# Masked cross-attention with residual, then a top-2 mixture-of-experts feed-forward layer

A Trainium2 kernel in raw Bass, and a series of changes to it. Each change is traced through the code, then its result is given.

The kernel gives each engine its own instruction queue and orders them with named semaphores. A software-pipelined loop over `STEPS` carries 32 token tiles of 128 rows through layer norm, the query projection, attention over 77 keys plus one pad key, the output projection with residual, a second layer norm and top-2 routing; matmul operands are split into a high and a low part and multiplied in three passes. The gpsimd queue scatters each normalised row twice into `slots` in DRAM, grouped by expert. A second phase walks the experts' tiles through the single row buffer `rowb`: the tensor engine transposes and multiplies, the scalar engine applies `Silu`, the vector engine scales by the routing weight. The gpsimd queue gathers the rows of `out_rows`, and after the addition scatters them back.

## The inputs

The reference program's inputs, by name, type and shape:

~~~text
x: float32 [2, 2048, 512]
ctx_1024: float32 [2, 77, 512]
mask_SxS2_bk1: bool [2048, 77]
L0_xattn_q_w: float32 [512, 512]
L0_xattn_q_b: float32 [512]
L0_xattn_k_w: float32 [512, 512]
L0_xattn_k_b: float32 [512]
L0_xattn_v_w: float32 [512, 512]
L0_xattn_v_b: float32 [512]
L0_xattn_o_w: float32 [512, 512]
L0_xattn_o_b: float32 [512]
L0_ffn_gate_w: float32 [8, 512]
L0_ffn_gate_up_proj: float32 [8, 512, 1024]
L0_ffn_down_proj: float32 [8, 512, 512]
~~~

## The kernel

This version passes the check below. Parts that the changes do not touch are left out, as marked.

~~~python
from contextlib import ExitStack
import concourse.bass as bass
from concourse import mybir
P = 128
F32 = mybir.dt.float32
F32R = mybir.dt.float32r
BF16 = mybir.dt.bfloat16
I32 = mybir.dt.int32
U32 = mybir.dt.uint32
U8 = mybir.dt.uint8
ALU = mybir.AluOpType
ACT = mybir.ActivationFunctionType
AX = mybir.AxisListType
B, S, D = 2, 2048, 512
KEYS, HEADS, HD = 77, 16, 32
KP = KEYS + 1
E, FF = 8, 512
LN_EPS, TOPK_EPS = 1e-5, 1e-9
C = D // P
HG = P // HD
J = HEADS // HG
GK = HG * KP
M = 3
MK = GK // M
VC = P + HG
TILES = B * S // P
GT = 4
GROUPS = TILES // GT
ROW = D + 1 + E
MINT = 3
REG = B * S + MINT * P
NOBODY = 8191
WCH = 6
MAXT = 2 * TILES + MINT * E
SCALE = 1.0 / float(HD) ** 0.5
MASKED = -1e30
assert GK % M == 0 and GK % 2 == 0
def build(nc, x, ctxT, mask, wq, q_b, wk, k_b, wv, v_b, wo, o_b, gw, gu, dn, out):
    with ExitStack() as ctx:
        def sb(name, shape, dt=F32):
            return ctx.enter_context(nc.sbuf_tensor(name, shape, dt))
        def sem(name):
            return ctx.enter_context(nc.semaphore(name))
        slots = nc.dram_tensor("slots", [E * REG, ROW], F32, kind="Internal").ap()
        xr_rows = x.rearrange("b s d -> (b s) d")
        out_rows = out.rearrange("b s d -> (b s) d")
        WE = C * (2 * FF) + C * D
        ops = sb("ops", [P, 4 * WE], F32R)
        CD = C * GT * P
        def part(at, inner):
            v = ops[:, at:at + 2 * CD].rearrange("p (h c n) -> p h c n", h=2, c=C)
            assert v.shape[3] == inner
            return v
# ... lines 54 to 71 left out
        SMW = HEADS * KP
# ... lines 73 to 133 left out
        bT, bQ, bS0, bS1, bP0, bP1, bV, bO = (
            ctx.enter_context(nc.psum_tensor(n, [P, 512], F32))
            for n in ("bT", "bQ", "bS0", "bS1", "bP0", "bP1", "bV", "bO"))
        bS, bP = [bS0, bS1], [bP0, bP1]
        names = """ld_wq ld_wo ld_wk ld_wv ld_ctx ld_mask ld_small mraw_set ctx_pad consts const_tiles
        cr_done wq_hi wq_lo wo_hi wo_lo kp kp_out kz k_hi k_lo vp v_tmp v_hi v_lo v_ones mask_done tok_done
        ln1 rs1d nm1d xn tx xh xl qp qh ql sp ma mxd sub ex_done pt ph pl pv rc cn tc ch cl op
        xb x2d ln2 rs2d nm2d hn th h2 rt lgd route dif_d exr hot_d rank
        counts pads zrow cchain
        rw whi wlo gt sgd th2 hh hl up hm tx2 rxh rxl dnp gat accd sct mshift m0""".split()
        s = {n: sem(n) for n in names}
        x_in = [sem(f"x_in{i}") for i in range(4)]
        xr_in = [sem(f"xr_in{i}") for i in range(2)]
        x_st = [sem(f"x_st{i}") for i in range(2)]
        scat = [sem(f"scat{i}") for i in range(2)]
        w_in = [sem(f"w_in{i}") for i in range(WCH)]
        def rows_of(g, i):
            return (i // 2) * S + (2 * g + i % 2) * P
        block = ctx.enter_context(nc.Block())
        def has(t):
            return 0 <= t < TILES
        ROUTE_STEPS = 27
        STEPS = range(-9, TILES + 6)
        @block.sync
        def _(sp):
            sp.dma_start(stage[:, 0:4 * D].rearrange("p (c n) -> p c n", c=C),
                         wq).then_inc(s["ld_wq"], 16)
            sp.dma_start(stage[:, 4 * D:8 * D].rearrange("p (c n) -> p c n", c=C),
                         wo).then_inc(s["ld_wo"], 16)
            sp.dma_start(stage[:, 8 * D:12 * D].rearrange("p (c n) -> p c n", c=C),
                         wk).then_inc(s["ld_wk"], 16)
            sp.dma_start(rflat[:, 0:4 * D].rearrange("p (c n) -> p c n", c=C),
                         wv).then_inc(s["ld_wv"], 16)
            def load_x(t):
                g, i = t // GT, t % GT
                if t >= 4:
                    sp.wait_ge(s["tx"], t - 3)
                elif i == 0:
                    sp.wait_ge(s["wq_hi"], 1)
                    sp.wait_ge(s["wq_lo"], 1)
                sp.dma_start(xin[:, i, :], xr_rows[bass.ds(rows_of(g, i), P), :]).then_inc(x_in[i], 16)
            for t in range(4):
                load_x(t)
            for st in STEPS:
                if 4 <= st + 12 < TILES:
                    load_x(st + 12)
                if has(st):
                    i = st % GT
                    if st >= 2:
                        sp.wait_ge(s["x2d"], st - 1)
                    elif st == 0:
                        sp.wait_ge(s["v_lo"], 2 * M)
                    sp.dma_start(xres[:, st % 2, :], xr_rows[bass.ds(rows_of(st // GT, i), P), :]).then_inc(xr_in[st % 2], 16)
                if has(st - 2):
                    t = st - 2
                    sp.wait_ge(s["x2d"], t + 1)
                    sp.dma_start(out_rows[bass.ds(rows_of(t // GT, t % GT), P), :], x2[:, t % 2, :]).then_inc(x_st[t % 2], 16)
            def load_w(e, ch):
                n = e * WCH + ch
                if n >= WCH:
                    sp.wait_ge(s["wlo"], n - WCH + 1)
                if ch < 4:
                    src = gu[e, ch * P:(ch + 1) * P, :]
                    sp.dma_start(wraw[:, ch, :], src).then_inc(w_in[ch], 16)
                else:
                    src = dn[e].rearrange("(c p) n -> p c n", p=P)[:, 2 * (ch - 4):2 * (ch - 4) + 2, :]
                    sp.dma_start(wraw[:, ch, :].rearrange("p (c n) -> p c n", c=2), src).then_inc(w_in[ch], 16)
            sp.wait_ge(s["pt"], TILES * J)
            sp.wait_ge(s["tc"], TILES)
            sp.wait_ge(s["rt"], TILES)
            for ch in range(WCH):
                load_w(0, ch)
            sp.wait_ge(s["counts"], 1)
            sp.wait_ge(s["zrow"], 2)
            for e in range(E):
                n = sp.value_load(ntok[0:1, e:e + 1], min_val=0, max_val=B * S)
                sp.dma_start(slots[bass.ds(n + e * REG, MINT * P), :].rearrange("(k p) n -> p k n", p=P),
                             padrow[:, None, :].broadcast_to([P, MINT, ROW])).then_inc(s["pads"], 16)
            sp.wait_ge(s["pads"], 16 * E)
            for q in scat:
                sp.wait_ge(q, 16 * TILES)
            def load_rows(e, k, t):
                sp.wait_ge(s["tx2"], t)
                sp.wait_ge(s["m0"], t)
                sp.dma_start(rowb, slots[bass.ds(k * P + e * REG, P), :]).then_inc(s["rw"], 16)
            for e in range(E):
                cnt = sp.value_load(ntile[0:1, e:e + 1], min_val=MINT, max_val=B * S // P)
                base = 1 + sp.value_load(tbase[0:1, e:e + 1], min_val=0, max_val=MAXT) if e else 0
                load_rows(e, 0, base)
                load_rows(e, 1, base + 1)
                if e + 1 < E:
                    for ch in range(WCH):
                        load_w(e + 1, ch)
                with sp.Fori(2, cnt) as k:
                    load_rows(e, k, base + k)
            tend = 1 + sp.value_load(tbase[0:1, E:E + 1], min_val=0, max_val=MAXT)
            load_rows(0, 0, tend)
        @block.gpsimd
        def _(pool):
            g_ = nc.gpsimd
            pool.dma_start(gw_s[:, :, :], gw).then_inc(s["ld_small"], 16)
            pool.dma_start(qb_s[:, :], q_b).then_inc(s["ld_small"], 16)
            pool.dma_start(kb_s[:, :], k_b).then_inc(s["ld_small"], 16)
            pool.dma_start(vb_s[:, :], v_b[None, :]).then_inc(s["ld_small"], 16)
            pool.dma_start(ob_s[:, :], o_b[None, :].broadcast_to([P, D])).then_inc(s["ld_small"], 16)
            g_.memset(ident[:, :], 0.0).then_inc(s["consts"], 1)
            g_.memset(tri[:, :], 1.0).then_inc(s["consts"], 1)
            g_.memset(hsel[:, :, :], 1.0).then_inc(s["consts"], 1)
            g_.memset(ones[:, :], 1.0).then_inc(s["const_tiles"], 1)
            g_.memset(ones1[:, :], 1.0).then_inc(s["const_tiles"], 1)
            g_.memset(mhalf[:, :], -0.5).then_inc(s["const_tiles"], 1)
            pool.wait_ge(s["consts"], 3)
            g_.affine_select(out=ident[:, :], in_=ident[:, :], compare_op=ALU.not_equal, fill=1.0, base=0,
                             pattern=[[-1, P]], channel_multiplier=1).then_inc(s["const_tiles"], 1)
            g_.affine_select(out=tri[:, :], in_=tri[:, :], compare_op=ALU.is_gt, fill=0.0, base=0,
                             pattern=[[1, P]], channel_multiplier=-1).then_inc(s["const_tiles"], 1)
            g_.affine_select(out=hsel[:, :, :], in_=hsel[:, :, :], compare_op=ALU.is_ge, fill=0.0, base=0,
                             pattern=[[MK, M], [-KP, HG]], channel_multiplier=1).then_inc(s["consts"], 1)
            pool.wait_ge(s["consts"], 4)
            g_.affine_select(out=hsel[:, :, :], in_=hsel[:, :, :], compare_op=ALU.is_ge, fill=0.0, base=KP - 1,
                             pattern=[[-MK, M], [KP, HG]], channel_multiplier=-1).then_inc(s["const_tiles"], 1)
            g_.iota(toki[:, :], pattern=[[2 * P, GROUPS], [S, 2], [P, 2]], base=0, channel_multiplier=1).then_inc(s["tok_done"], 1)
            g_.iota(iota8i[:, :], pattern=[[1, E]], base=0, channel_multiplier=0).then_inc(s["tok_done"], 1)
            g_.iota(firsti[:, :], pattern=[[REG, E]], base=0, channel_multiplier=0).then_inc(s["tok_done"], 1)
            g_.memset(picked[:, GT, :], 0.0).then_inc(s["const_tiles"], 1)
            def rstd(t, ve, rs, mv, nm, from_, rsd, nmd, per):
                i = t % 4
                pool.wait_ge(s[from_], per * t + per)
                g_.tensor_tensor(rs[:, i, :], ve[:, i, :], mhalf[:, :], ALU.pow).then_inc(s[rsd], 1)
                pool.wait_ge(s[rsd], t + 1)
                g_.tensor_scalar(nm[:, i, :], mv[:, i, 0:1], rs[:, i, 0:1], -1.0, ALU.mult, ALU.mult).then_inc(s[nmd], 1)
            for st in STEPS:
                if has(st - 3):
                    rstd(st - 3, ve2, rs2, mv2, nm2, "ln2", "rs2d", "nm2d", 3)
                if has(st + 9):
                    if st + 9 == 0:
                        pool.wait_ge(s["const_tiles"], 3)
                    rstd(st + 9, ve1, rs1, mv1, nm1, "ln1", "rs1d", "nm1d", 3)
                if has(st):
                    if st == 0:
                        pool.wait_ge(s["ld_small"], 16 * 5)
                    pool.wait_ge(xr_in[st % 2], 16 * (st // 2 + 1))
                    g_.tensor_tensor(xres[:, st % 2, :], xres[:, st % 2, :], ob_s[:, :], ALU.add).then_inc(s["xb"], 1)
                    pool.wait_ge(s["mxd"], st + 1)
                    v = smx[:, st % 2, :].rearrange("p (h n) -> p h n", h=HEADS)
                    g_.tensor_tensor(v, v, mxs[:, st % 2, :, None].broadcast_to([P, HEADS, KP]),
                                     ALU.subtract).then_inc(s["sub"], 1)
                g2 = (st - 8) // GT
                if (st - 8) % GT == 0 and 0 <= g2 < GROUPS:
                    pool.wait_ge(s["route"], ROUTE_STEPS * (g2 + 1))
                    for i in range(GT):
                        for k in range(2):
                            pool.indirect_dma_start(
                                out=slots[:, :], out_offset=bass.IndirectOffsetOnAxis(ap=sloti[:, g2 % 2, k, i:i + 1], axis=0),
                                in_=rows[:, g2 % 2, i, :], in_offset=None).then_inc(scat[g2 % 2], 16)
            for q in x_st:
                pool.wait_ge(q, 16 * TILES // 2)
            g_.memset(padrow[:, :], 0.0).then_inc(s["zrow"], 1)
            pool.wait_ge(s["zrow"], 1)
            g_.memset(padrow[:, D:D + 1].bitcast(U32), NOBODY).then_inc(s["zrow"], 1)
            g_.memset(got, 0.0).then_inc(s["zrow"], 1)
            pool.wait_ge(s["zrow"], 3)
            def combine(t):
                pool.indirect_dma_start(
                    out=got, out_offset=None, in_=out_rows[:, :],
                    in_offset=bass.IndirectOffsetOnAxis(ap=meta[2][:, 0:1], axis=0),
                    bounds_check=B * S - 1, oob_is_err=False).then_inc(s["gat"], 16)
                pool.wait_ge(s["accd"], t + 1)
                g_.tensor_tensor(idle[:, :], zero[:, 0:1], zero[:, 0:1], ALU.add)
                pool.indirect_dma_start(
                    out=out_rows[:, :], out_offset=bass.IndirectOffsetOnAxis(ap=meta[2][:, 0:1], axis=0),
                    in_=acc, in_offset=None,
                    bounds_check=B * S - 1, oob_is_err=False).then_inc(s["sct"], 16)
            def move(to, of):
                return g_.tensor_tensor(meta[to][:, :], meta[of][:, :], zero[:, :], ALU.add)
            def shift(t):
                pool.wait_ge(s["sct"], 16 * t)
                pool.wait_ge(s["m0"], t + 2)
                move(2, 1).then_inc(s["mshift"], 1)
                pool.wait_ge(s["mshift"], 2 * t + 1)
                move(1, 0).then_inc(s["mshift"], 1)
            pool.wait_ge(s["m0"], 1)
            g_.memset(zero[:, :], 0).then_inc(s["zrow"], 1)
            pool.wait_ge(s["zrow"], 4)
            move(1, 0).then_inc(s["zrow"], 1)
            pool.wait_ge(s["counts"], 1)
            for e in range(E):
                cnt = pool.value_load(ntile[0:1, e:e + 1], min_val=MINT, max_val=B * S // P)
                base = 1 + pool.value_load(tbase[0:1, e:e + 1], min_val=0, max_val=MAXT) if e else 0
                with pool.Fori(0, cnt) as k:
                    shift(base + k)
                    combine(base + k)
            tend = 1 + pool.value_load(tbase[0:1, E:E + 1], min_val=0, max_val=MAXT)
            pool.wait_ge(s["sct"], 16 * tend)
        @block.scalar
        def _(act):
            a = nc.scalar
            def copy(o, i):
                return a.activation(o, i, ACT.Copy)
            cx = rflat[:, 4 * D:4 * D + C * B * KP].rearrange("p (c b n) -> p c b n", c=C, b=B)
            def ph(t, j):
                n = 4 * t + j
                act.wait_ge(s["pt"], n + 1)
                if n >= 2:
                    act.wait_ge(s["pv"], n - 1)
                copy(pT[0:MK, j % 2, 0, :], bP[j % 2][0:MK, 0:M * P]).then_inc(s["ph"], 1)
# ... lines 340 to 342 left out
            act.wait_ge(s["mraw_set"], 1)
            act.dma_start(mraw[:, :, 0:KEYS], mask).then_inc(s["ld_mask"], 16)
            act.wait_ge(s["ld_wq"], 16)
            copy(wq_s[:, 0].rearrange("p c n -> p (c n)"), stage[:, 0:4 * D]).then_inc(s["wq_hi"], 1)
            act.wait_ge(s["ld_wo"], 16)
            copy(wo_s[:, 0].rearrange("p c n -> p (c n)"), stage[:, 4 * D:8 * D]).then_inc(s["wo_hi"], 1)
            act.wait_ge(s["ld_small"], 16 * 5)
            ktmp = x2[:, 0, 0:B * KEYS].rearrange("p (b n) -> p b n", b=B)
            for j in range(J):
# ... lines 352 to 367 left out
            def norm(t, dst, src, rs, nm):
                i = t % 4
                return a.activation(dst, src, ACT.Identity, scale=rs[:, i, 0:1], bias=nm[:, i, 0:1])
            for st in STEPS:
# ... lines 372 to 374 left out
                if has(st + 8):
                    t = st + 8
                    act.wait_ge(s["tx"], t + 1)
                    if t >= 8 and t % GT == 0:
                        act.wait_ge(s["qp"], 4 * (t // GT - 1))
                    copy(xT[(t // GT) % 2][:, 0, :, (t % GT) * P:(t % GT + 1) * P],
                         bT[:, :].rearrange("p (c n) -> p c n", c=C)).then_inc(s["xh"], 1)
                if has(st - 1):
                    ph(st - 1, 1)
                gq = g + 1
                if 0 <= gq < GROUPS:
                    act.wait_ge(s["qp"], 4 * gq + i + 1)
                    if gq >= 2 and i == 0:
                        act.wait_ge(s["sp"], 16 * (gq - 1))
                    a.activation(qT[gq % 2][:, 0, i, :], bQ[:, :], ACT.Identity,
                                 bias=qb_s[:, i:i + 1]).then_inc(s["qh"], 1)
                if has(st - 3):
                    t = st - 3
                    act.wait_ge(s["nm2d"], t + 1)
                    act.wait_ge(s["x2d"], t + 1)
                    if t % GT == 0 and t >= 2 * GT:
                        act.wait_ge(scat[(t // GT) % 2], 16 * 2 * GT * (t // GT // 2))
                    norm(t, rows[:, (t // GT) % 2, t % GT, 0:D], x2[:, t % 2, :], rs2, nm2).then_inc(s["hn"], 1)
                if has(st - 2):
                    t = st - 2
                    act.wait_ge(s["tc"], t + 1)
                    if t >= 1:
                        act.wait_ge(s["op"], t)
                    copy(cT[:, 0, :], bT[:, :]).then_inc(s["ch"], 1)
                if has(st - 1):
                    ph(st - 1, 2)
                    ph(st - 1, 3)
                if has(st):
                    act.wait_ge(s["sub"], st + 1)
# ... lines 409 to 418 left out
                gr = (st - 6) // GT
                if (st - 6) % GT == 0 and 0 <= gr < GROUPS:
                    act.wait_ge(s["dif_d"], gr + 1)
                    a.activation(ex[:, :, :], dif[:, :, :], ACT.Exp).then_inc(s["exr"], 1)
            def split_hi(e, ch):
                n = e * WCH + ch
                act.wait_ge(w_in[ch], 16 * (e + 1))
                w = e % 2
                dst = (w_gu[w][0][:, ch, :] if ch < 4 else
                       w_dn[w][0][:, 2 * (ch - 4):2 * (ch - 4) + 2, :].rearrange("p c n -> p (c n)"))
                copy(dst, wraw[:, ch, :]).then_inc(s["whi"], 1)
            act.wait_ge(s["qp"], 4 * GROUPS)
            for ch in range(WCH):
                split_hi(0, ch)
            act.wait_ge(s["op"], TILES)
            act.wait_ge(s["counts"], 1)
            def silu(t):
                act.wait_ge(s["gt"], t + 1)
                act.wait_ge(s["hm"], t)
                a.activation(sg, bS0[:, :], ACT.Silu).then_inc(s["sgd"], 1)
            def hidden_hi(p):
                act.wait_ge(s["th2"], p + 1)
                if not isinstance(p, int) or p > 0:
                    act.wait_ge(s["dnp"], p)
                copy(hT[:, 0, :], bT[:, :]).then_inc(s["hh"], 1)
            def rows_hi(t):
                act.wait_ge(s["tx2"], t + 1)
                if not isinstance(t, int) or t > 0:
                    act.wait_ge(s["up"], t)
                copy(rT[:, 0, :], bQ[:, :]).then_inc(s["rxh"], 1)
            rows_hi(0)
            for e in range(E):
                cnt = act.value_load(ntile[0:1, e:e + 1], min_val=MINT, max_val=B * S // P)
                before = act.value_load(tbase[0:1, e:e + 1], min_val=0, max_val=MAXT) if e else -1
                for k in range(2):
                    p = before + k
# ... lines 455 to 471 left out
        def _(dve):
            v = nc.vector
            def f(ap):
                return ap.bitcast(F32)
            def lo(dst, full, hi):
                return v.tensor_tensor(dst, full, f(hi), ALU.subtract)
            cx = rflat[:, 4 * D:4 * D + C * B * KP].rearrange("p (c b n) -> p c b n", c=C, b=B)
            cr = rflat[:, 4 * D + C * B * KP:4 * D + C * B * KP + C * GK].rearrange("p (c h n) -> p c h n", c=C, h=HG)
            v.memset(rflat[:, 4 * D:4 * D + C * B * KP], 0.0).then_inc(s["ctx_pad"], 1)
            v.memset(mraw[:, :, :], 1).then_inc(s["mraw_set"], 1)
            v.memset(f(kflat), 0.0).then_inc(s["kz"], 1)
            v.memset(f(vbd[:, 1, :, :, :, :].rearrange("p b j m n -> p (b j m n)")), 0.0).then_inc(s["kz"], 1)
            dve.wait_ge(s["wq_hi"], 1)
            lo(wq_s[:, 1].rearrange("p c n -> p (c n)"), stage[:, 0:4 * D],
               wq_s[:, 0].rearrange("p c n -> p (c n)")).then_inc(s["wq_lo"], 1)
            dve.wait_ge(s["tok_done"], 3)
            v.tensor_copy(iota8[:, :], iota8i[:, :]).then_inc(s["tok_done"], 1)
            v.tensor_copy(count[:, :], firsti[:, :]).then_inc(s["tok_done"], 1)
            v.tensor_copy(first[:, :], firsti[:, :]).then_inc(s["tok_done"], 1)
            dve.wait_ge(s["ld_mask"], 16)
            v.tensor_scalar(mbias[:, :, :], mraw[:, :, :], MASKED, None, ALU.mult).then_inc(s["mask_done"], 1)
            def ln(t, src, stt, mv, ve, name):
                i = t % 4
                v.bn_stats(stt[:, i, :], src).then_inc(s[name], 1)
                dve.wait_ge(s[name], 3 * t + 1)
                v.bn_aggr(mv[:, i, :], stt[:, i, :]).then_inc(s[name], 1)
                dve.wait_ge(s[name], 3 * t + 2)
                v.tensor_scalar(ve[:, i, :], mv[:, i, 1:2], LN_EPS, None, ALU.add).then_inc(s[name], 1)
            def ln_x(t):
                dve.wait_ge(x_in[t % 4], 16 * (t // 4 + 1))
                ln(t, xin[:, t % 4, :], st1, mv1, ve1, "ln1")
            dve.wait_ge(s["ld_ctx"], 16 * B)
            for b in range(B):
                if b:
                    dve.wait_ge(s["vp"], M * b)
                for c in range(C):
                    r = v.tensor_copy(cr[:, c], cx[:, c, b, None, :].broadcast_to([P, HG, KP]))
                r.then_inc(s["cr_done"], 1)
                if b == 0:
# ... lines 511 to 518 left out
                for m in range(M):
# ... lines 520 to 527 left out
                    v.tensor_copy(vbd[0:MK, 0, b, :, m, P:VC],
                                  hsel[0:MK, m, None, :].broadcast_to([MK, J, HG])).then_inc(s["v_ones"], 1)
                    dve.wait_ge(s["v_hi"], n + 1)
                    lo(vbd[0:MK, 1, b, :, m, 0:P], vt, vbd[0:MK, 0, b, :, m, 0:P]).then_inc(s["v_lo"], 1)
# ... lines 532 to 534 left out
            def pl(t, j):
                dve.wait_ge(s["ph"], 4 * t + j + 1)
                lo(pT[0:MK, j % 2, 1, :], bP[j % 2][0:MK, 0:M * P], pT[0:MK, j % 2, 0, :]).then_inc(s["pl"], 1)
            def mask_add(t, j):
                dve.wait_ge(s["sp"], 4 * t + j + 1)
                if t >= 2 and j == 0:
                    dve.wait_ge(s["pt"], 4 * (t - 1))
                if t == 0 and j == 0:
                    dve.wait_ge(s["wo_lo"], 1)
                    dve.wait_ge(s["kp"], J)
                g, i = t // GT, t % GT
                mt = 2 * g + i % 2
                v.tensor_tensor(smx[:, t % 2, j * GK:(j + 1) * GK].rearrange("p (h n) -> p h n", h=HG),
                                bS[j % 2][:, 0:GK].rearrange("p (h n) -> p h n", h=HG),
                                mbias[:, bass.ds(mt, 1), :].broadcast_to([P, HG, KP]), ALU.add).then_inc(s["ma"], 1)
            def context(t, h):
                dve.wait_ge(s["pv"], 4 * t + 2 * h + 2)
                pvv = bV[:, 0:2 * VC].rearrange("p (j n) -> p j n", j=2)
                v.reciprocal(rden[:, h], pvv[:, :, P:VC]).then_inc(s["rc"], 1)
                dve.wait_ge(s["rc"], 2 * t + h + 1)
                if t >= 2 and h == 0:
                    dve.wait_ge(s["tc"], t - 1)
                v.tensor_tensor(ctok[:, t % 2, h * 256:(h + 1) * 256].rearrange("p (j h n) -> p j h n", j=2, h=HG),
                                pvv[:, :, 0:P].rearrange("p j (h n) -> p j h n", h=HG),
                                rden[:, h, :, :, None].broadcast_to([P, 2, HG, HD]), ALU.mult).then_inc(s["cn"], 1)
            def route_1(g):
                n = [ROUTE_STEPS * g]
                def link(ins):
                    n[0] += 1
                    ins.then_inc(s["route"], 1)
                    dve.wait_ge(s["route"], n[0])
                for i in range(GT):
                    r = v.max(top[:, i, :], lg[:, g % 2, i, :])
                    if i == GT - 1:
                        link(r)
                    else:
                        r.then_inc(s["route"], 1)
                        n[0] += 1
                for i in range(GT):
# ... lines 574 to 576 left out
                    else:
                        r.then_inc(s["route"], 1)
                        n[0] += 1
                v.tensor_tensor(dif[:, :, :], top[:, :, :], top[:, :, 0:1].broadcast_to([P, GT, E]),
# ... lines 581 to 585 left out
                link(r)
                v.tensor_tensor(picked[:, 0:GT, :], hot[:, 0], hot[:, 1], ALU.add).then_inc(s["hot_d"], 1)
                return n[0]
            def route_2(g, at):
                n = [at]
                def link(ins):
                    n[0] += 1
                    ins.then_inc(s["route"], 1)
                    dve.wait_ge(s["route"], n[0])
                q = g % 2
                dve.wait_ge(s["exr"], g + 1)
# ... lines 597 to 608 left out
                v.tensor_tensor(slot[:, :, :], bT[:, 0:GT * E].rearrange("p (t e) -> p t e", t=GT),
                                count[:, None, :].broadcast_to([P, GT, E]), ALU.add).then_inc(s["hot_d"], 1)
                dve.wait_ge(s["hot_d"], 3 * g + 2)
                v.tensor_tensor(count[:, :], count[:, :], bT[:, GT * E:GT * E + E], ALU.add).then_inc(s["hot_d"], 1)
                for k in range(2):
                    link(v.tensor_tensor(tmp[:, :, :], slot[:, :, :], hot[:, k], ALU.mult))
                    link(v.tensor_reduce(slotf[:, k, :], tmp[:, :, :], AX.X, ALU.add))
                v.tensor_copy(sloti[:, q, :, :], slotf[:, :, :]).then_inc(s["route"], 1)
                assert n[0] + 1 == ROUTE_STEPS * (g + 1)
            at = 0
            for st in STEPS:
# ... lines 620 to 643 left out
                if 0 <= gq < GROUPS:
                    dve.wait_ge(s["qh"], 4 * gq + i + 1)
                    v.scalar_tensor_tensor(qT[gq % 2][:, 1, i, :], bQ[:, :], qb_s[:, i:i + 1], f(qT[gq % 2][:, 0, i, :]),
                                           ALU.add, ALU.subtract).then_inc(s["ql"], 1)
                if has(st - 2):
                    dve.wait_ge(s["ch"], st - 1)
# ... lines 650 to 654 left out
                if has(st - 2):
                    t = st - 2
                    dve.wait_ge(s["op"], t + 1)
                    dve.wait_ge(s["xb"], t + 1)
                    if t >= 2:
                        dve.wait_ge(x_st[t % 2], 16 * (t // 2))
                        dve.wait_ge(s["hn"], t - 1)
                    v.tensor_tensor(x2[:, t % 2, :], bO[:, :], xres[:, t % 2, :], ALU.add).then_inc(s["x2d"], 1)
                    dve.wait_ge(s["x2d"], t + 1)
                    ln(t, x2[:, t % 2, :], st2, mv2, ve2, "ln2")
# ... lines 665 to 675 left out
                if (st - 7) % GT == 0 and 0 <= gr < GROUPS:
                    route_2(gr, at)
            dve.wait_ge(s["hot_d"], 3 * GROUPS)
            v.tensor_tensor(ntok[:, :], count[:, :], first[:, :], ALU.subtract).then_inc(s["cchain"], 1)
            dve.wait_ge(s["cchain"], 1)
            v.tensor_scalar(ntile[:, :], ntok[:, :], float(P - 1), None, ALU.add).then_inc(s["cchain"], 1)
            dve.wait_ge(s["cchain"], 2)
            v.tensor_scalar(ntile[:, :], ntile[:, :], 7, None, ALU.logical_shift_right).then_inc(s["cchain"], 1)
            dve.wait_ge(s["cchain"], 3)
            v.tensor_scalar(ntile[:, :], ntile[:, :], float(MINT), None, ALU.max).then_inc(s["cchain"], 1)
            v.memset(tbase[:, 0:1], -1).then_inc(s["cchain"], 1)
            for e in range(E):
                dve.wait_ge(s["cchain"], 5 + e)
                v.tensor_tensor(tbase[:, e + 1:e + 2], tbase[:, e:e + 1], ntile[:, e:e + 1], ALU.add).then_inc(s["cchain"], 1)
            dve.wait_ge(s["cchain"], 5 + E)
            v.memset(zs[:, :, :], 0.0).then_inc(s["counts"], 1)
            def split_lo(e, ch):
                n = e * WCH + ch
                dve.wait_ge(s["whi"], n + 1)
                w = e % 2
                def at_(h):
                    return (w_gu[w][h][:, ch, :] if ch < 4 else
                            w_dn[w][h][:, 2 * (ch - 4):2 * (ch - 4) + 2, :].rearrange("p c n -> p (c n)"))
                lo(at_(1), wraw[:, ch, :], at_(0)).then_inc(s["wlo"], 1)
            for ch in range(WCH):
                split_lo(0, ch)
            def rows_lo(p):
                dve.wait_ge(s["rxh"], p + 3)
                lo(rT[:, 1, :], bQ[:, :], rT[:, 0, :]).then_inc(s["rxl"], 1)
                if not isinstance(p, int) or p > -1:
                    dve.wait_ge(s["mshift"], 2 * p + 2)
                elif p == -1:
                    dve.wait_ge(s["zrow"], 5)
                v.tensor_copy(meta[0][:, :], rowb[:, D:ROW].bitcast(U32)).then_inc(s["m0"], 1)
            def hidden_lo(p):
                dve.wait_ge(s["hh"], p + 1)
                lo(hT[:, 1, :], bT[:, :], hT[:, 0, :]).then_inc(s["hl"], 1)
            def hidden(t):
                dve.wait_ge(s["sgd"], t + 1)
                dve.wait_ge(s["up"], t + 1)
                dve.wait_ge(s["th2"], t) if not isinstance(t, int) or t > 0 else None
                v.tensor_tensor(hid, bS1[:, :], sg, ALU.mult).then_inc(s["hm"], 1)
            def accumulate(e, p):
                dve.wait_ge(s["dnp"], p + 1)
                dve.wait_ge(s["gat"], 16 * p + 16)
                v.scalar_tensor_tensor(acc, bO[:, :], meta[2][:, 1 + e:2 + e].bitcast(F32), got, ALU.mult, ALU.add).then_inc(s["accd"], 1)
            rows_lo(-2)
            for e in range(E):
# ... lines 724 to 746 left out
        def _(pe):
            te = nc.tensor
            def three(o, ws, xs, n):
                for c in range(n):
                    for at, (a, b) in enumerate(((0, 0), (0, 1), (1, 0))):
                        r = te.matmul(o, ws(a, c), xs(b, c), start=(c == 0 and at == 0),
                                      stop=(c == n - 1 and at == 2))
                return r
            def transposes(bank, src):
                for c in range(C):
                    r = te.transpose(bank[:, c * P:(c + 1) * P], src[:, c * P:(c + 1) * P], ident[:, :])
                return r
# ... lines 759 to 771 left out
            pe.wait_ge(s["ld_wv"], 16)
            pe.wait_ge(s["ld_small"], 16 * 5)
            pe.wait_ge(s["const_tiles"], 7)
            pe.wait_ge(s["kp_out"], J)
# ... lines 776 to 786 left out
            def scores(t, j):
                g, b = t // GT, (t % GT) // 2
                if t % GT == 0 and j == 0:
                    pe.wait_ge(s["ql"], 4 * (g + 1))
                if t == 0 and j == 0:
                    pe.wait_ge(s["k_lo"], J * HG)
                n = 4 * t + j
                if n >= 2:
                    pe.wait_ge(s["ma"], n - 1)
                cs = slice((t % GT) * P, (t % GT + 1) * P)
                q = qT[g % 2]
                three(bS[j % 2][:, 0:GK], lambda h, c: q[:, h, j, cs], lambda h, c: kbd[:, h, b, j, :], 1).then_inc(s["sp"], 1)
            def probs_T(t, j):
                n = 4 * t + j
                if j == 0:
                    pe.wait_ge(s["ex_done"], t + 1)
                if n >= 2:
                    pe.wait_ge(s["pl"], n - 1)
                for m in range(M):
                    at = j * GK + m * MK
                    r = te.transpose(bP[j % 2][0:MK, m * P:(m + 1) * P], smx[:, t % 2, at:at + MK], ident[:, :])
                r.then_inc(s["pt"], 1)
            def values(t, j):
                b = (t % GT) // 2
                pe.wait_ge(s["pl"], 4 * t + j + 1)
                if j % 2 == 0 and (t or j):
                    pe.wait_ge(s["cn"], 2 * t + j // 2)
                if t == 0 and j == 0:
                    pe.wait_ge(s["v_lo"], B * M)
                three(bV[:, (j % 2) * VC:(j % 2 + 1) * VC],
                      lambda h, m: pT[0:MK, j % 2, h, m * P:(m + 1) * P],
                      lambda h, m: vbd[0:MK, h, b, j, m, :], M).then_inc(s["pv"], 1)
            for st in STEPS:
# ... lines 820 to 853 left out
                if has(st - 2):
                    t = st - 2
                    pe.wait_ge(s["cn"], 2 * t + 2)
                    pe.wait_ge(s["xl"], min(TILES, st + 9))
                    if not has(st + 8):
                        pe.wait_ge(s["lgd"], st - 3) if st - 3 > 0 else None
                        if (st - 8) % GT == 0 and st - 8 >= 0:
                            pe.wait_ge(s["hot_d"], 3 * ((st - 8) // GT + 1))
# ... lines 862 to 867 left out
                if has(st - 3):
                    t = st - 3
                    pe.wait_ge(s["hn"], t + 1)
                    pe.wait_ge(s["cl"], min(TILES, st - 1))
                    if t >= 1:
                        pe.wait_ge(s["lgd"], t)
                    transposes(bT, rows[:, (t // GT) % 2, t % GT, 0:D]).then_inc(s["th"], 1)
                if has(st - 2):
                    t = st - 2
# ... lines 877 to 903 left out
            def rows_T(t):
                pe.wait_ge(s["rw"], 16 * t + 16)
                if not isinstance(t, int) or t > 0:
                    pe.wait_ge(s["rxl"], t)
                transposes(bQ, rowb[:, 0:D]).then_inc(s["tx2"], 1)
            def half(t, w, u):
                cs = slice(u * FF, (u + 1) * FF)
                return three(bS[u][:, :], lambda h, c: rT[:, h, c * P:(c + 1) * P], lambda h, c: w_gu[w][h][:, c, cs], C)
            def gates(t, w):
                pe.wait_ge(s["rxl"], t + 1)
                if not isinstance(t, int) or t > 0:
                    pe.wait_ge(s["sgd"], t)
                half(t, w, 0).then_inc(s["gt"], 1)
            def hidden_T(p):
                pe.wait_ge(s["hm"], p + 1)
                if not isinstance(p, int) or p > 0:
                    pe.wait_ge(s["hl"], p)
                transposes(bT, hid).then_inc(s["th2"], 1)
            def ups(t, w):
                half(t, w, 1).then_inc(s["up"], 1)
            def down(p, w):
                pe.wait_ge(s["hl"], p + 1)
                if not isinstance(p, int) or p > 0:
                    pe.wait_ge(s["accd"], p)
                three(bO[:, :], lambda h, c: hT[:, h, c * P:(c + 1) * P], lambda h, c: w_dn[w][h][:, c, :], C).then_inc(s["dnp"], 1)
# ... lines 929 to 953 left out
_INS = ["x", "ctxT", "mask", "wq", "q_b", "wk", "k_b", "wv", "v_b", "wo", "o_b", "gw", "gu", "dn"]
def kernel(x, ctx_1024, mask_SxS2_bk1, L0_xattn_q_w, L0_xattn_q_b, L0_xattn_k_w, L0_xattn_k_b,
           L0_xattn_v_w, L0_xattn_v_b, L0_xattn_o_w, L0_xattn_o_b, L0_ffn_gate_w, L0_ffn_gate_up_proj,
           L0_ffn_down_proj):
    import numpy as np
    import concourse.bacc as bacc
    from concourse.bass_utils import run_bass_kernel_spmd
    def rows_first(a):
        a = np.asarray(a)
        return np.ascontiguousarray(a.reshape(-1, P, a.shape[1]).transpose(1, 0, 2))
    def by_head_group(b):
        return np.ascontiguousarray(np.asarray(b).reshape(J, P).T)
    def turned(w):
        return rows_first(np.asarray(w).T)
    given = {
        "x": x, "ctxT": np.stack([turned(c) for c in np.asarray(ctx_1024)]),
        "mask": rows_first(mask_SxS2_bk1),
        "wq": turned(L0_xattn_q_w), "q_b": by_head_group(L0_xattn_q_b),
        "wk": turned(L0_xattn_k_w), "k_b": by_head_group(L0_xattn_k_b),
        "wv": turned(L0_xattn_v_w), "v_b": L0_xattn_v_b, "wo": turned(L0_xattn_o_w), "o_b": L0_xattn_o_b,
        "gw": turned(L0_ffn_gate_w), "gu": L0_ffn_gate_up_proj, "dn": L0_ffn_down_proj,
    }
    nc = bacc.Bacc("TRN2", target_bir_lowering=False, num_devices=1)
    arrays, args = {}, []
    for name in _INS:
        a = np.ascontiguousarray(given[name])
        arrays[f"in_{name}"] = a
        args.append(nc.dram_tensor(f"in_{name}", a.shape, mybir.dt.from_np(a.dtype), kind="ExternalInput").ap())
    args.append(nc.dram_tensor("out_0", (B, S, D), F32, kind="ExternalOutput").ap())
# ... lines 983 to 986 left out
~~~

## The check

Each version is built for the chip and then run in the instruction-level simulator with its race detector on. The run must end, and the outputs must be finite and agree with the reference within bounds. A version can fail by a data race (a PSUM bank conflict among them), a semaphore race, a deadlock, NaN or inf, wrong values, a read of memory that it has not written, or a refusal by the build. The simulator fills memory that was never written with NaN and refuses most reads of bytes that still belong to an earlier tile.

## Change 1, to the kernel above

This one passes the check and is taken as given; a later change starts from it.

~~~diff
--- before.py
+++ after.py
@@ -434,7 +434,8 @@
             act.wait_ge(s["counts"], 1)
             def silu(t):
                 act.wait_ge(s["gt"], t + 1)
-                act.wait_ge(s["hm"], t)
+                if not isinstance(t, int) or t > 0:
+                    act.wait_ge(s["hm"], t)
                 a.activation(sg, bS0[:, :], ACT.Silu).then_inc(s["sgd"], 1)
             def hidden_hi(p):
                 act.wait_ge(s["th2"], p + 1)
~~~

## Change 2, to the kernel above

~~~diff
--- before.py
+++ after.py
@@ -33,7 +33,6 @@
 WCH = 6
 MAXT = 2 * TILES + MINT * E
 SCALE = 1.0 / float(HD) ** 0.5
-MASKED = -1e30
 assert GK % M == 0 and GK % 2 == 0
 def build(nc, x, ctxT, mask, wq, q_b, wk, k_b, wv, v_b, wo, o_b, gw, gu, dn, out):
     with ExitStack() as ctx:
@@ -175,8 +174,8 @@
             for t in range(4):
                 load_x(t)
             for st in STEPS:
-                if 4 <= st + 12 < TILES:
-                    load_x(st + 12)
+                if has(st + 13):
+                    load_x(st + 13) if st + 13 >= 4 else None
                 if has(st):
                     i = st % GT
                     if st >= 2:
@@ -489,7 +488,7 @@
             v.tensor_copy(count[:, :], firsti[:, :]).then_inc(s["tok_done"], 1)
             v.tensor_copy(first[:, :], firsti[:, :]).then_inc(s["tok_done"], 1)
             dve.wait_ge(s["ld_mask"], 16)
-            v.tensor_scalar(mbias[:, :, :], mraw[:, :, :], MASKED, None, ALU.mult).then_inc(s["mask_done"], 1)
+            v.tensor_scalar(mbias[:, :, :], mraw[:, :, :], -3e38, 3e38, ALU.mult, ALU.mult).then_inc(s["mask_done"], 1)
             def ln(t, src, stt, mv, ve, name):
                 i = t % 4
                 v.bn_stats(stt[:, i, :], src).then_inc(s[name], 1)
@@ -967,7 +966,7 @@
         return rows_first(np.asarray(w).T)
     given = {
         "x": x, "ctxT": np.stack([turned(c) for c in np.asarray(ctx_1024)]),
-        "mask": rows_first(mask_SxS2_bk1),
+        "mask": rows_first(np.asarray(mask_SxS2_bk1).view(np.uint8)),
         "wq": turned(L0_xattn_q_w), "q_b": by_head_group(L0_xattn_q_b),
         "wk": turned(L0_xattn_k_w), "k_b": by_head_group(L0_xattn_k_b),
         "wv": turned(L0_xattn_v_w), "v_b": L0_xattn_v_b, "wo": turned(L0_xattn_o_w), "o_b": L0_xattn_o_b,
~~~

The change builds `mbias` by multiplying the mask by -3e38 and then 3e38, passes the mask as `uint8`, and issues each later `load_x` one step sooner. Two things are to be checked: whether the softmax stays finite with the `mbias` values so produced, and whether the `tx` count that `load_x(st + 13)` awaits is reachable without the `xres` load queued behind it.

`v.memset(mraw[:, :, :], 1)` fills the mask buffer and the mask DMA overwrites only columns `0:KEYS`, so column 77 holds 1 in every row, as does each masked key. The new line multiplies by -3e38 and then by 3e38. For a 1 that is -9e76, far beyond float32's largest magnitude of about 3.4e38. The Trainium skill's page "VectorE: DVE Perf Modes" states that the engine computes in FP32, so the product is -inf, where `MASKED` gave a finite -1e30. `mbias` therefore holds infinities in every row, which the check refuses. A softmax row with an unmasked key would survive on the chip, since `Exp` of -inf is 0; a fully masked row would subtract -inf from -inf and give NaN.

The first moved load is `load_x(4)` at step -9, which awaits `tx` at 1. That transpose needs `ln_x(0)`, which follows the `mbias` write on the vector queue. The infinities are thus formed before any such `tx` wait can pass; `mask_add(0, 0)` then reads `mbias` at step 0 without needing `load_x(13)` or the `xres` load behind it, so the second place does not decide.

Verdict: it produces NaN or inf.

Result: the version produced NaN or inf.

~~~text
NonfiniteError: mbias has 38400 nonfinite elements, 96.15384615384616%
~~~

## Change 3, on top of change 1

~~~diff
--- before.py
+++ after.py
@@ -145,7 +145,7 @@
         x_in = [sem(f"x_in{i}") for i in range(4)]
         xr_in = [sem(f"xr_in{i}") for i in range(2)]
         x_st = [sem(f"x_st{i}") for i in range(2)]
-        scat = [sem(f"scat{i}") for i in range(2)]
+        scat = [sem(f"scat{i}") for i in range(GT)]
         w_in = [sem(f"w_in{i}") for i in range(WCH)]
         def rows_of(g, i):
             return (i // 2) * S + (2 * g + i % 2) * P
@@ -211,10 +211,11 @@
                              padrow[:, None, :].broadcast_to([P, MINT, ROW])).then_inc(s["pads"], 16)
             sp.wait_ge(s["pads"], 16 * E)
             for q in scat:
-                sp.wait_ge(q, 16 * TILES)
+                sp.wait_ge(q, 16 * 2 * GROUPS)
             def load_rows(e, k, t):
-                sp.wait_ge(s["tx2"], t)
-                sp.wait_ge(s["m0"], t)
+                if not isinstance(t, int) or t > 0:
+                    sp.wait_ge(s["tx2"], t)
+                    sp.wait_ge(s["m0"], t)
                 sp.dma_start(rowb, slots[bass.ds(k * P + e * REG, P), :]).then_inc(s["rw"], 16)
             for e in range(E):
                 cnt = sp.value_load(ntile[0:1, e:e + 1], min_val=MINT, max_val=B * S // P)
@@ -265,6 +266,12 @@
             for st in STEPS:
                 if has(st - 3):
                     rstd(st - 3, ve2, rs2, mv2, nm2, "ln2", "rs2d", "nm2d", 3)
+                if has(st - 1):
+                    t = st - 1
+                    if t == 0:
+                        pool.wait_ge(s["ld_small"], 16 * 5)
+                    pool.wait_ge(xr_in[t % 2], 16 * (t // 2 + 1))
+                    g_.tensor_tensor(xres[:, t % 2, :], xres[:, t % 2, :], ob_s[:, :], ALU.add).then_inc(s["xb"], 1)
                 if has(st + 9):
                     if st + 9 == 0:
                         pool.wait_ge(s["const_tiles"], 3)
@@ -278,14 +285,16 @@
                     v = smx[:, st % 2, :].rearrange("p (h n) -> p h n", h=HEADS)
                     g_.tensor_tensor(v, v, mxs[:, st % 2, :, None].broadcast_to([P, HEADS, KP]),
                                      ALU.subtract).then_inc(s["sub"], 1)
-                g2 = (st - 8) // GT
-                if (st - 8) % GT == 0 and 0 <= g2 < GROUPS:
-                    pool.wait_ge(s["route"], ROUTE_STEPS * (g2 + 1))
-                    for i in range(GT):
-                        for k in range(2):
-                            pool.indirect_dma_start(
-                                out=slots[:, :], out_offset=bass.IndirectOffsetOnAxis(ap=sloti[:, g2 % 2, k, i:i + 1], axis=0),
-                                in_=rows[:, g2 % 2, i, :], in_offset=None).then_inc(scat[g2 % 2], 16)
+                if has(st - 8):
+                    g2, i = (st - 8) // GT, (st - 8) % GT
+                    if i == 0:
+                        pool.wait_ge(s["route"], ROUTE_STEPS * (g2 + 1))
+                    if g2:
+                        pool.wait_ge(scat[i], 16 * 2 * g2)
+                    for k in range(2):
+                        pool.indirect_dma_start(
+                            out=slots[:, :], out_offset=bass.IndirectOffsetOnAxis(ap=sloti[:, g2 % 2, k, i:i + 1], axis=0),
+                            in_=rows[:, g2 % 2, i, :], in_offset=None).then_inc(scat[i], 16)
             for q in x_st:
                 pool.wait_ge(q, 16 * TILES // 2)
             g_.memset(padrow[:, :], 0.0).then_inc(s["zrow"], 1)
@@ -304,10 +313,10 @@
                     out=out_rows[:, :], out_offset=bass.IndirectOffsetOnAxis(ap=meta[2][:, 0:1], axis=0),
                     in_=acc, in_offset=None,
                     bounds_check=B * S - 1, oob_is_err=False).then_inc(s["sct"], 16)
+                pool.wait_ge(s["sct"], 16 * t + 16)
             def move(to, of):
                 return g_.tensor_tensor(meta[to][:, :], meta[of][:, :], zero[:, :], ALU.add)
             def shift(t):
-                pool.wait_ge(s["sct"], 16 * t)
                 pool.wait_ge(s["m0"], t + 2)
                 move(2, 1).then_inc(s["mshift"], 1)
                 pool.wait_ge(s["mshift"], 2 * t + 1)
@@ -392,8 +401,8 @@
                     t = st - 3
                     act.wait_ge(s["nm2d"], t + 1)
                     act.wait_ge(s["x2d"], t + 1)
-                    if t % GT == 0 and t >= 2 * GT:
-                        act.wait_ge(scat[(t // GT) % 2], 16 * 2 * GT * (t // GT // 2))
+                    if t >= 2 * GT:
+                        act.wait_ge(scat[t % GT], 16 * 2 * (t // GT - 1))
                     norm(t, rows[:, (t // GT) % 2, t % GT, 0:D], x2[:, t % 2, :], rs2, nm2).then_inc(s["hn"], 1)
                 if has(st - 2):
                     t = st - 2
~~~

The change gives `scat` one semaphore per tile position, scatters one tile per step, adds an `ob_s` addition for tile `st - 1`, moves the `sct` wait into `combine`, and guards the waits in `load_rows`. Two things are to be checked: whether each tile's `xres` receives `ob_s` once with one `xb` increment, and whether `STEPS` reaches every tile's scatter so each `scat[i]` attains `16 * 2 * GROUPS`.

At step 0 the `has(st)` branch, which the diff leaves in place, adds `ob_s` to `xres[:, 0, :]` and raises `xb`. At step 1 the new `has(st - 1)` branch has `t` = 0 and adds `ob_s` to the same slot again, raising `xb` a second time. Its waits, `ld_small` at 80 and `xr_in[0]` at 16, count loads; both were already met at step 0 and say nothing of the first addition. So the second addition reads `xres` with no semaphore after the gpsimd write before it. On the chip each core would meet its own partitions again in turn, but the bias would still be added twice.

`STEPS` ends at step 37, so `has(st - 8)` reaches tile 29 only. Tiles 30 and 31 are never scattered; `scat[2]` and `scat[3]` stop at 7 × 32 = 224, and the sync wait for 256 could never pass. That second fault lies after the loop, while the race on `xres` arises at step 1.

Verdict: it fails with a data race.

Result: the version failed with a data race.

~~~text
RaceCondition: Single-core race (core 0)
READ(xres) without proper synchronization with prior op WRITE(xres) which is Pool instruction #45, but this READ is only synchronized with Pool instructions through #43.
Prior Instruction I-918 :  PL TensorTensor wait:S[xr_in0]>=16 out=[dt.float32@xres_set:[[1024, 128], [1, 512]]] in=[dt.float32@xres_set:[[1024, 128], [1, 512]], dt.float32@ob_s_set:[[512, 128], [1, 512]]] op=AluOpType.add  update:S[xb]++1
Current Instruction I-923 :  PL TensorTensor wait:S[xr_in0]>=16 out=[dt.float32@xres_set:[[1024, 128], [1, 512]]] in=[dt.float32@xres_set:[[1024, 128], [1, 512]], dt.float32@ob_s_set:[[512, 128], [1, 512]]] op=AluOpType.add  update:S[xb]++1
~~~

## Change 4, to the kernel above

This one passes the check and is taken as given; some later changes start from it.

~~~diff
--- before.py
+++ after.py
@@ -213,8 +213,9 @@
             for q in scat:
                 sp.wait_ge(q, 16 * TILES)
             def load_rows(e, k, t):
-                sp.wait_ge(s["tx2"], t)
-                sp.wait_ge(s["m0"], t)
+                if not isinstance(t, int) or t > 0:
+                    sp.wait_ge(s["tx2"], t)
+                    sp.wait_ge(s["m0"], t)
                 sp.dma_start(rowb, slots[bass.ds(k * P + e * REG, P), :]).then_inc(s["rw"], 16)
             for e in range(E):
                 cnt = sp.value_load(ntile[0:1, e:e + 1], min_val=MINT, max_val=B * S // P)
~~~

## Change 5, on top of change 4

~~~diff
--- before.py
+++ after.py
@@ -145,7 +145,7 @@
         x_in = [sem(f"x_in{i}") for i in range(4)]
         xr_in = [sem(f"xr_in{i}") for i in range(2)]
         x_st = [sem(f"x_st{i}") for i in range(2)]
-        scat = [sem(f"scat{i}") for i in range(2)]
+        scat = [sem(f"scat{i}") for i in range(GT)]
         w_in = [sem(f"w_in{i}") for i in range(WCH)]
         def rows_of(g, i):
             return (i // 2) * S + (2 * g + i % 2) * P
@@ -153,7 +153,7 @@
         def has(t):
             return 0 <= t < TILES
         ROUTE_STEPS = 27
-        STEPS = range(-9, TILES + 6)
+        STEPS = range(-9, TILES + 8)
         @block.sync
         def _(sp):
             sp.dma_start(stage[:, 0:4 * D].rearrange("p (c n) -> p c n", c=C),
@@ -211,7 +211,7 @@
                              padrow[:, None, :].broadcast_to([P, MINT, ROW])).then_inc(s["pads"], 16)
             sp.wait_ge(s["pads"], 16 * E)
             for q in scat:
-                sp.wait_ge(q, 16 * TILES)
+                sp.wait_ge(q, 16 * 2 * GROUPS)
             def load_rows(e, k, t):
                 if not isinstance(t, int) or t > 0:
                     sp.wait_ge(s["tx2"], t)
@@ -266,27 +266,31 @@
             for st in STEPS:
                 if has(st - 3):
                     rstd(st - 3, ve2, rs2, mv2, nm2, "ln2", "rs2d", "nm2d", 3)
+                if has(st - 1):
+                    t = st - 1
+                    if t == 0:
+                        pool.wait_ge(s["ld_small"], 16 * 5)
+                    pool.wait_ge(xr_in[t % 2], 16 * (t // 2 + 1))
+                    g_.tensor_tensor(xres[:, t % 2, :], xres[:, t % 2, :], ob_s[:, :], ALU.add).then_inc(s["xb"], 1)
                 if has(st + 9):
                     if st + 9 == 0:
                         pool.wait_ge(s["const_tiles"], 3)
                     rstd(st + 9, ve1, rs1, mv1, nm1, "ln1", "rs1d", "nm1d", 3)
                 if has(st):
-                    if st == 0:
-                        pool.wait_ge(s["ld_small"], 16 * 5)
-                    pool.wait_ge(xr_in[st % 2], 16 * (st // 2 + 1))
-                    g_.tensor_tensor(xres[:, st % 2, :], xres[:, st % 2, :], ob_s[:, :], ALU.add).then_inc(s["xb"], 1)
                     pool.wait_ge(s["mxd"], st + 1)
                     v = smx[:, st % 2, :].rearrange("p (h n) -> p h n", h=HEADS)
                     g_.tensor_tensor(v, v, mxs[:, st % 2, :, None].broadcast_to([P, HEADS, KP]),
                                      ALU.subtract).then_inc(s["sub"], 1)
-                g2 = (st - 8) // GT
-                if (st - 8) % GT == 0 and 0 <= g2 < GROUPS:
-                    pool.wait_ge(s["route"], ROUTE_STEPS * (g2 + 1))
-                    for i in range(GT):
-                        for k in range(2):
-                            pool.indirect_dma_start(
-                                out=slots[:, :], out_offset=bass.IndirectOffsetOnAxis(ap=sloti[:, g2 % 2, k, i:i + 1], axis=0),
-                                in_=rows[:, g2 % 2, i, :], in_offset=None).then_inc(scat[g2 % 2], 16)
+                if has(st - 8):
+                    g2, i = (st - 8) // GT, (st - 8) % GT
+                    if i == 0:
+                        pool.wait_ge(s["route"], ROUTE_STEPS * (g2 + 1))
+                    if g2:
+                        pool.wait_ge(scat[i], 16 * 2 * g2)
+                    for k in range(2):
+                        pool.indirect_dma_start(
+                            out=slots[:, :], out_offset=bass.IndirectOffsetOnAxis(ap=sloti[:, g2 % 2, k, i:i + 1], axis=0),
+                            in_=rows[:, g2 % 2, i, :], in_offset=None).then_inc(scat[i], 16)
             for q in x_st:
                 pool.wait_ge(q, 16 * TILES // 2)
             g_.memset(padrow[:, :], 0.0).then_inc(s["zrow"], 1)
@@ -308,7 +312,6 @@
             def move(to, of):
                 return g_.tensor_tensor(meta[to][:, :], meta[of][:, :], zero[:, :], ALU.add)
             def shift(t):
-                pool.wait_ge(s["sct"], 16 * t)
                 pool.wait_ge(s["m0"], t + 2)
                 move(2, 1).then_inc(s["mshift"], 1)
                 pool.wait_ge(s["mshift"], 2 * t + 1)
@@ -393,8 +396,8 @@
                     t = st - 3
                     act.wait_ge(s["nm2d"], t + 1)
                     act.wait_ge(s["x2d"], t + 1)
-                    if t % GT == 0 and t >= 2 * GT:
-                        act.wait_ge(scat[(t // GT) % 2], 16 * 2 * GT * (t // GT // 2))
+                    if t >= 2 * GT:
+                        act.wait_ge(scat[t % GT], 16 * 2 * (t // GT - 1))
                     norm(t, rows[:, (t // GT) % 2, t % GT, 0:D], x2[:, t % 2, :], rs2, nm2).then_inc(s["hn"], 1)
                 if has(st - 2):
                     t = st - 2
@@ -435,7 +438,8 @@
             act.wait_ge(s["counts"], 1)
             def silu(t):
                 act.wait_ge(s["gt"], t + 1)
-                act.wait_ge(s["hm"], t)
+                if not isinstance(t, int) or t > 0:
+                    act.wait_ge(s["hm"], t)
                 a.activation(sg, bS0[:, :], ACT.Silu).then_inc(s["sgd"], 1)
             def hidden_hi(p):
                 act.wait_ge(s["th2"], p + 1)
~~~

The change scatters one tile per step under per-position `scat` semaphores, lengthens `STEPS`, moves the `ob_s` addition one step later, drops `shift`'s `sct` wait, and guards `silu`'s `hm` wait. Two things are to be checked: whether each `combine` scatter finishes before `meta[2]` is overwritten and `out_rows` gathered again, and whether `norm`'s `scat[t % GT]` wait covers both scatters reading the `rows` slot it overwrites.

`combine(t)` ends with a scatter that takes its row indices from `meta[2][:, 0:1]` and adds 16 to `sct` on completion. `shift(t + 1)` follows on the gpsimd queue, and its `move(2, 1)` overwrites `meta[2]`. The wait left before that move is `m0` at its tile plus 2. For `shift(1)` this is 3, raised by `rows_lo(0)` after `rxh` at 3 and `mshift` at 2; `mshift` reached 2 in `shift(0)`, and neither count is raised by a scatter. `pool.wait_ge(s["sct"], 16 * tend)` stands after the last loop. So tile 1's move writes `meta[2]` while tile 0's scatter may still read it. The next gather is likewise unordered after the scatter's writes to `out_rows`, a second fault; the move comes first.

Tile `t` reuses the `rows` slot of tile `t - 8`. Each tile adds 2 × 16 to its `scat[t % GT]`, and `norm` waits for 32 × (`t // GT` - 1): tile 8 needs 32, both scatters of tile 0. The gpsimd wait on `scat[i]` keeps later groups out of that count, so this place holds.

Verdict: it fails with a data race.

Result: the version failed with a data race.

~~~text
RaceCondition: Single-core race (core 0)
WRITE(meta2) without proper synchronization with prior op READ(meta2) that updates sct to 16, but this WRITE only waited on sct >= 0.
Prior Instruction I-1534 :  PL DMACopy out=[dt.float32@out_0_set:[[512, 4096], [1, 512]]] in=[dt.float32@x2_set+512:[[1024, 128], [1, 512]], dt.uint32@meta2_set:[[9, 128], [1, 1]], R[Pool_val_4095_1532]] queue=qPoolDynamic mode=Copy oob_is_err=False cce_op=AluOpType.bypass single_packet=False ant_dge_precooked=False  update:S[sct]+=16
Current Instruction I-1518 :  PL TensorTensor wait:S[m0]>=R[Pool_tmp_1515] out=[dt.uint32@meta2_set:[[9, 128], [1, 9]]] in=[dt.uint32@meta1_set:[[9, 128], [1, 9]], dt.uint32@zero_set:[[9, 128], [1, 9]]] op=AluOpType.add  update:S[mshift]++1
~~~

## Change 6, on top of change 4

~~~diff
--- before.py
+++ after.py
@@ -305,10 +305,10 @@
                     out=out_rows[:, :], out_offset=bass.IndirectOffsetOnAxis(ap=meta[2][:, 0:1], axis=0),
                     in_=acc, in_offset=None,
                     bounds_check=B * S - 1, oob_is_err=False).then_inc(s["sct"], 16)
+                pool.wait_ge(s["sct"], 16 * t + 16)
             def move(to, of):
                 return g_.tensor_tensor(meta[to][:, :], meta[of][:, :], zero[:, :], ALU.add)
             def shift(t):
-                pool.wait_ge(s["sct"], 16 * t)
                 pool.wait_ge(s["m0"], t + 2)
                 move(2, 1).then_inc(s["mshift"], 1)
                 pool.wait_ge(s["mshift"], 2 * t + 1)
@@ -435,7 +435,8 @@
             act.wait_ge(s["counts"], 1)
             def silu(t):
                 act.wait_ge(s["gt"], t + 1)
-                act.wait_ge(s["hm"], t)
+                if not isinstance(t, int) or t > 0:
+                    act.wait_ge(s["hm"], t)
                 a.activation(sg, bS0[:, :], ACT.Silu).then_inc(s["sgd"], 1)
             def hidden_hi(p):
                 act.wait_ge(s["th2"], p + 1)
~~~

The change moves the gpsimd wait on `sct` from the start of `shift` to the end of `combine`, as `16 * t + 16`, and makes `silu` skip its `hm` wait when `t` is the integer 0. Two things are to be checked: whether each scatter completes before `meta[2]` is overwritten and `out_rows` gathered again, and whether every `silu` after the first still waits for `hidden` to read `sg`.

Each scatter in `combine(t)` adds 16 to `sct`, and one is issued per tile. The new line waits for `16 * t + 16`, the full count of tiles 0 to `t`, before the trip ends. `shift(t + 1)` comes after it on the same queue, so `move(2, 1)` overwrites `meta[2]` only when the scatter has used its indices, and the gather of `combine(t + 1)` reads `out_rows` only when the rows have landed. `acc` is covered too: `accumulate` for tile `t + 1` waits for `gat` at `16 * t + 32`, and that gather is issued behind this wait. `shift(0)` has no scatter before it. The awaited scatter is already issued, with `accd` at `t + 1` already met, so the wait depends on nothing behind it.

In `silu` the skipped wait is `hm` at 0, met on arrival. For an integer above 0 or a register the guard is true and `hm` at `t` is awaited. `hidden(t - 1)` raises `hm` to `t` after reading `sg`, so each later `Activation` write to `sg` follows its previous reader.

Verdict: it passes the check.

Result: the version passed the check.

## Change 7, on top of change 6

~~~diff
--- before.py
+++ after.py
@@ -305,10 +305,10 @@
                     out=out_rows[:, :], out_offset=bass.IndirectOffsetOnAxis(ap=meta[2][:, 0:1], axis=0),
                     in_=acc, in_offset=None,
                     bounds_check=B * S - 1, oob_is_err=False).then_inc(s["sct"], 16)
-                pool.wait_ge(s["sct"], 16 * t + 16)
             def move(to, of):
                 return g_.tensor_tensor(meta[to][:, :], meta[of][:, :], zero[:, :], ALU.add)
             def shift(t):
+                pool.wait_ge(s["sct"], 16 * t)
                 pool.wait_ge(s["m0"], t + 2)
                 move(2, 1).then_inc(s["mshift"], 1)
                 pool.wait_ge(s["mshift"], 2 * t + 1)
~~~

The change moves the gpsimd wait on `sct` from the end of `combine`, at `16 * t + 16`, to the start of `shift`, at `16 * t`. Two things are to be checked: whether the previous tile's scatter completes before `shift` overwrites `meta[2]` and the next gather reads `out_rows`, and whether the last tile's scatter is awaited before the queue ends.

`combine(t - 1)` issues the scatter that brings `sct` to `16 * t`, and `shift(t)` now opens with a wait for exactly that. Between the two lie the loop's end and, at an expert boundary, `value_load` of `ntile` and `tbase`; neither touches `meta[2]`, `acc` or `out_rows`. `move(2, 1)` stands behind the wait, so the scatter's indices are used before `meta[2]` changes. The gather in `combine(t)` stands behind `shift(t)`, so it reads `out_rows` after those rows have landed. `accumulate` for tile `t` waits for `gat` at `16 * t + 16`, raised by that gather, so `acc` is not rewritten under the scatter. At `t` = 0 the wait is for 0 and no scatter precedes it.

`tbase` starts at -1 and adds every `ntile`, so `tend`, `1 + tbase[E]`, is the number of tiles in all. The last tile is `tend - 1`, and its scatter raises `sct` to `16 * tend`. `pool.wait_ge(s["sct"], 16 * tend)` closes the gpsimd queue on that full count, so the last rows have landed before it ends.

Verdict: it passes the check.

Result: the version passed the check.
